# LoRA stage of the MoE kernel: residual moved into the base weight, output step moved to ScalarE, steps and tail reordered across engines

A Trainium2 kernel in raw Bass, reviewed for correctness before it was run.

## The reference

~~~python
import numpy as np
import jax
import jax.numpy as jnp
def _softmax(x, axis=-1):
    return jax.nn.softmax(x, axis=axis)
def _gelu(x):
    return jax.nn.gelu(x, approximate=True)
def _silu(x):
    return jax.nn.silu(x)
def _sigmoid(x):
    return jax.nn.sigmoid(x)
def _layernorm(x, axis=-1, eps=1e-05):
    m = jnp.mean(x, axis=axis, keepdims=True)
    v = jnp.var(x, axis=axis, keepdims=True)
    return (x - m) / jnp.sqrt(v + eps)
def _scatter_add(tgt, idx, src, axis=0):
    return tgt.at[idx].add(src)
def _segment_sum(src, seg, n):
    return jax.ops.segment_sum(src, seg, n)
kernel_name = 'mk_cond_resid_d2_seqx_r8_a81c6f'
def setup_inputs(seed: int=0):
    np.random.seed(seed)
    _w = jnp.asarray
    def _rec_inputs():
        import jax
        import jax.numpy as jnp
        _rk = jax.random.key(seed)
        x = 7.22e-05 + 1 * jax.random.normal(jax.random.fold_in(_rk, 1), (128, 32, 128), jnp.float32)
        _lenS = 32 - jax.random.randint(jax.random.fold_in(_rk, 7), (128,), 0, max(1, 32 // 4) + 1, jnp.int32)
        _lenS2 = 32 - jax.random.randint(jax.random.fold_in(_rk, 8), (128,), 0, max(1, 32 // 4) + 1, jnp.int32)
        cond_8 = -0.104238 + 1.01173 * jax.random.normal(jax.random.fold_in(_rk, 11), (128, 8), jnp.float32)
        return (x, cond_8)
    x, cond_8 = _rec_inputs()
    def _L0_cond_setup():
        import jax, jax.numpy as jnp
        import numpy as np
        TOP_K = 2
        NUM_MOE_LAYERS = 12
        def _gemma_mlp(x, gate_w, up_w, down_w):
            g = jnp.einsum('bsh,hi->bsi', x, gate_w)
            u = jnp.einsum('bsh,hi->bsi', x, up_w)
            return jnp.einsum('bsi,ih->bsh', jax.nn.gelu(g, approximate=True) * u, down_w)
        key = jax.random.key(seed)
        ks = jax.random.split(key, 8)
        B, S, H, I, E = (32, 32, 128, 512, 8)
        std = 0.02
        return {'x': jax.random.normal(ks[0], (B, S, H), jnp.float32), 'router_logits': jax.random.normal(ks[1], (B, E), jnp.float32), 'skill_gate': jax.random.normal(ks[2], (E, H, I), jnp.float32) * std, 'skill_up': jax.random.normal(ks[3], (E, H, I), jnp.float32) * std, 'skill_down': jax.random.normal(ks[4], (E, I, H), jnp.float32) * std, 'shared_gate': jax.random.normal(ks[5], (H, I), jnp.float32) * std, 'shared_up': jax.random.normal(ks[6], (H, I), jnp.float32) * std, 'shared_down': jax.random.normal(ks[7], (I, H), jnp.float32) * std}
    _L0_cond_all = _L0_cond_setup()
    _L0_cond_in = {k: v for k, v in _L0_cond_all.items() if k in ('skill_gate', 'skill_up', 'skill_down', 'shared_gate', 'shared_up', 'shared_down')}
    del _L0_cond_all
    def _L1_cond_setup():
        import jax, jax.numpy as jnp
        import numpy as np
        R = 16
        ALPHA = 32.0
        SCALING = ALPHA / R
        key = jax.random.key(seed)
        ks = jax.random.split(key, 6)
        B, T, C, O, E = (16, 1500, 128, 128, 8)
        x = jax.random.normal(ks[0], (B, T, C), dtype=jnp.float32)
        w = jax.random.uniform(ks[1], (B, E), dtype=jnp.float32)
        W_base = jax.random.normal(ks[2], (O, C), dtype=jnp.float32) * 0.02
        b_base = jax.random.normal(ks[3], (O,), dtype=jnp.float32) * 0.02
        As = jax.random.normal(ks[4], (E, R, C), dtype=jnp.float32) * 0.02
        Bs = jax.random.normal(ks[5], (E, O, R), dtype=jnp.float32) * 0.02
        return {'x': x, 'w': w, 'W_base': W_base, 'b_base': b_base, 'As': As, 'Bs': Bs}
    _L1_cond_all = _L1_cond_setup()
    _L1_cond_in = {k: v for k, v in _L1_cond_all.items() if k in ('W_base', 'b_base', 'As', 'Bs')}
    del _L1_cond_all
    return {'x': x, 'cond_8': cond_8, 'L0_cond_skill_gate': _L0_cond_in['skill_gate'], 'L0_cond_skill_up': _L0_cond_in['skill_up'], 'L0_cond_skill_down': _L0_cond_in['skill_down'], 'L0_cond_shared_gate': _L0_cond_in['shared_gate'], 'L0_cond_shared_up': _L0_cond_in['shared_up'], 'L0_cond_shared_down': _L0_cond_in['shared_down'], 'L1_cond_W_base': _L1_cond_in['W_base'], 'L1_cond_b_base': _L1_cond_in['b_base'], 'L1_cond_As': _L1_cond_in['As'], 'L1_cond_Bs': _L1_cond_in['Bs']}
def reference(x, cond_8, L0_cond_skill_gate, L0_cond_skill_up, L0_cond_skill_down, L0_cond_shared_gate, L0_cond_shared_up, L0_cond_shared_down, L1_cond_W_base, L1_cond_b_base, L1_cond_As, L1_cond_Bs):
    import jax
    import jax.numpy as jnp
    def _L0_cond_ref(x, router_logits, skill_gate, skill_up, skill_down, shared_gate, shared_up, shared_down):
        import jax, jax.numpy as jnp
        import numpy as np
        TOP_K = 2
        NUM_MOE_LAYERS = 12
        def _gemma_mlp(x, gate_w, up_w, down_w):
            g = jnp.einsum('bsh,hi->bsi', x, gate_w)
            u = jnp.einsum('bsh,hi->bsi', x, up_w)
            return jnp.einsum('bsi,ih->bsh', jax.nn.gelu(g, approximate=True) * u, down_w)
        B = x.shape[0]
        E = skill_gate.shape[0]
        rw = jax.nn.softmax(router_logits.astype(jnp.float32), axis=-1)
        w, sel = jax.lax.top_k(rw, TOP_K)
        w = w / w.sum(axis=-1, keepdims=True)
        w = w.astype(x.dtype)
        scale = 1.0 / NUM_MOE_LAYERS
        w = scale * w + (1.0 - scale) * jax.lax.stop_gradient(w)
        dense_w = jnp.zeros((B, E), x.dtype).at[jnp.arange(B)[:, None], sel].add(w)
        def step(acc, params):
            g, u, d, we = params
            return (acc + we[:, None, None] * _gemma_mlp(x, g, u, d), None)
        out, _ = jax.lax.scan(step, jnp.zeros_like(x), (skill_gate, skill_up, skill_down, dense_w.T))
        out = out + _gemma_mlp(x, shared_gate, shared_up, shared_down)
        return out
    def _L1_cond_ref(x, w, W_base, b_base, As, Bs):
        import jax, jax.numpy as jnp
        import numpy as np
        R = 16
        ALPHA = 32.0
        SCALING = ALPHA / R
        out = jnp.einsum('btc,oc->bto', x, W_base) + b_base
        h = jnp.einsum('btc,erc->bter', x, As)
        lora = jnp.einsum('bter,eor,be->bto', h, Bs, w)
        return out + lora * SCALING
    x = x + _L0_cond_ref(x, cond_8, L0_cond_skill_gate, L0_cond_skill_up, L0_cond_skill_down, L0_cond_shared_gate, L0_cond_shared_up, L0_cond_shared_down)
    x = x + _L1_cond_ref(x, cond_8, L1_cond_W_base, L1_cond_b_base, L1_cond_As, L1_cond_Bs)
    return x
_drawn_inputs = setup_inputs
def setup_inputs(seed=0):
    import zlib
    import numpy as np
    out = dict(_drawn_inputs(seed))
    spreads = {}
    factors = {'L0_cond_skill_gate': 6.34,
     'L0_cond_skill_up': 6.284,
     'L0_cond_skill_down': 6.271,
     'L0_cond_shared_gate': 4.733,
     'L0_cond_shared_up': 4.652,
     'L0_cond_shared_down': 4.648,
     'L1_cond_b_base': 9.89}
    for name, (base, spread) in spreads.items():
        noise = np.random.default_rng([zlib.crc32(name.encode()), seed]).standard_normal(out[name].shape)
        drawn = base * np.exp(spread * noise) if base else spread * noise
        out[name] = jnp.asarray(drawn.astype(out[name].dtype))
    for name, factor in factors.items():
        out[name] = (out[name] * factor).astype(out[name].dtype)
    return out
~~~

## The kernel before

This version passed the check below.

~~~python
from contextlib import ExitStack
import numpy as np
import concourse.bass as bass
from concourse import mybir
P = 128
B, S, H, I = 128, 32, 128, 512
E, K = 8, 2
R, LORA_SCALE = 16, 2.0
NUM_MOE_LAYERS = 12
T = 16
N = T * S
TILES = B // T
UNITS = (K * B + E * (T - 1)) // T
SLOTS = UNITS * T
NB = I // P
FIRST = 2
LAST = TILES - FIRST
ALL = TILES + UNITS
GU = 2 * I
WC = GU + NB * H
X_EARLY = 3
NC = 3
CH = WC // NC
C_TRI, C_ID, C_ONE, C_IOTA, C_K16, C_TRI8, C_B, C_END = np.cumsum(
    [0, P, P, P, SLOTS, E, E * E, 1]).tolist()
def constants():
    c = np.zeros((P, C_END), np.float32)
    i = np.arange(P)
    c[:, C_TRI:C_ID] = i[:, None] < i[None, :]
    c[:, C_ID:C_ONE] = np.eye(P)
    c[:, C_ONE:C_IOTA] = 1.0
    c[:, C_IOTA:C_K16] = np.arange(SLOTS)
    c[:, C_K16:C_TRI8] = T * np.arange(E)
    e = np.arange(E)
    c[:, C_TRI8:C_B] = (e[None, :] < e[:, None]).reshape(1, -1)
    c[:, C_B] = i
    return c
def moe_lora_kernel(nc, xT, cond, condT, skill_w, shared_w, lora_w, bias, const, outT):
    f32, f32r = mybir.dt.float32, mybir.dt.float32r
    i32, u32 = mybir.dt.int32, mybir.dt.uint32
    ALU, ACT, AX = mybir.AluOpType, mybir.ActivationFunctionType, mybir.AxisListType
    ENG = mybir.EngineType
    ds = bass.ds
    with ExitStack() as ctx:
        def sb(name, shape, dt=f32):
            return ctx.enter_context(nc.sbuf_tensor(name, shape, dt))
        def bank(name):
            return ctx.enter_context(nc.psum_tensor(name, [P, N], f32))
        def sem(name):
            return ctx.enter_context(nc.semaphore(name))
        acc = sb("acc", [P, B * S])
        x_hl = sb("x_hl", [P, B, 2, S], f32r)
        y = sb("y", [P, SLOTS * S])
        w_raw = [sb(f"w_raw{i}", [P, WC]) for i in range(2)]
        w_hi = [sb(f"w_hi{i}", [P, WC], f32r) for i in range(2)]
        w_lo = [sb(f"w_lo{i}", [P, WC], f32r) for i in range(2)]
        sh_hi = sb("sh_hi", [P, WC], f32r)
        sh_lo = sb("sh_lo", [P, WC], f32r)
        xg = [sb(f"xg{i}", [P, 2, N], f32r) for i in range(2)]
        g = [sb(f"g{i}", [P, N]) for i in range(2)]
        a_hi = [sb(f"a_hi{j}", [P, N], f32r) for j in range(NB)]
        a_lo = [sb(f"a_lo{j}", [P, N], f32r) for j in range(NB)]
        lora_raw = sb("lora_raw", [P, 3 * P])
        lora_hi = sb("lora_hi", [P, 3 * P], f32r)
        lora_lo = sb("lora_lo", [P, 3 * P], f32r)
        bias_sb = sb("bias_sb", [P, 1])
        cond_er = sb("cond_er", [P, B])
        z_hi = [sb(f"z_hi{i}", [P, N], f32r) for i in range(2)]
        z_lo = [sb(f"z_lo{i}", [P, N], f32r) for i in range(2)]
        h_hi = sb("h_hi", [P, N], f32r)
        h_lo = sb("h_lo", [P, N], f32r)
        pair, *out_sb = (w_raw[0][:, i * N:(i + 1) * N] for i in range(3))
        const_sb = sb("const_sb", [P, C_END])
        logits = sb("logits", [P, E])
        negmax = sb("negmax", [P, 2])
        expd = sb("expd", [P, E])
        expsum = sb("expsum", [P, 2])
        probs = sb("probs", [P, E])
        top = sb("top", [P, 8])
        top_i = sb("top_i", [P, 8], u32)
        top_f = sb("top_f", [P, K])
        hot = sb("hot", [P, K, E])
        chosen = sb("chosen", [P, E])
        topsum = sb("topsum", [P, 2])
        wn = sb("wn", [P, 3, K])
        w_rep = sb("w_rep", [P, 2, K, P], f32r)
        b_rep = sb("b_rep", [P, P], f32r)
        pos_rep = sb("pos_rep", [P, K, P], f32r)
        ident = sb("ident", [P, P], f32r)
        more = sb("more", [P, E, E])
        tiles_of = sb("tiles_of", [P, E])
        before = sb("before", [P, E, E])
        start = sb("start", [P, E])
        place = sb("place", [P, E])
        place_k = sb("place_k", [P, K, E])
        pos = sb("pos", [P, K])
        past = sb("past", [1, UNITS, E - 1])
        expert_f = sb("expert_f", [1, UNITS])
        at_slot = sb("at_slot", [P, K, SLOTS], f32r)
        w_slot = sb("w_slot", [P, SLOTS])
        expert_i = sb("expert_i", [1, 32], i32)
        slot_i = sb("slot_i", [1, SLOTS], i32)
        pos_i = sb("pos_i", [1, B, K], i32)
        G = [bank("G0"), bank("G1")]
        U = [bank("U0"), bank("U1")]
        D = [bank("D0"), bank("D1")]
        HB, OB = bank("HB"), bank("OB")
        cond_in, const_in = sem("cond_in"), sem("const_in")
        shared_in, x0_in = sem("shared_in"), sem("x0_in")
        shared_down_in = sem("shared_down_in")
        x_in = [sem(f"x{t}_in") for t in range(1, TILES)]
        lora_in, bias_in, cond_er_in = sem("lora_in"), sem("bias_in"), sem("cond_er_in")
        raw_in = [sem("raw0_in"), sem("raw1_in")]
        negmax_ready, exp_done = sem("negmax_ready"), sem("exp_done")
        chosen_ready, counts_done = sem("chosen_ready"), sem("counts_done")
        rep_ready = sem("rep_ready")
        expert_ready, slots_ready = sem("expert_ready"), sem("slots_ready")
        tables_done, tables_ready = sem("tables_done"), sem("tables_ready")
        sh_hi_done, sh_lo_done = sem("sh_hi_done"), sem("sh_lo_done")
        x_hi_done, x0_lo_done, x_lo_done = sem("x_hi_done"), sem("x0_lo_done"), sem("x_lo_done")
        lora_hi_done, lora_split = sem("lora_hi_done"), sem("lora_split")
        whi_done, wlo_done = sem("whi_done"), sem("wlo_done")
        gathered = sem("gathered")
        gate_done, up_done, down_done = sem("gate_done"), sem("up_done"), sem("down_done")
        gelu_done, mul_done = sem("gelu_done"), sem("mul_done")
        ahi_done, alo_done = sem("ahi_done"), sem("alo_done")
        y_done = sem("y_done")
        pair_done, pairs_added = sem("pair_done"), sem("pairs_added")
        zhi_done, zlo_done = sem("zhi_done"), sem("zlo_done")
        h_done, hw_done = sem("h_done"), sem("hw_done")
        hhi_done, hlo_done = sem("hhi_done"), sem("hlo_done")
        o_done, out_ready = sem("o_done"), sem("out_ready")
        stored = [sem("stored0"), sem("stored1")]
        dve_step = sem("dve_step")
        block = ctx.enter_context(nc.Block())
        LORA_ORDER = [*range(FIRST, TILES - 1), 0, 1, TILES - 1]
        TAIL = {
            5: ((xg[0][:, 0, :], xg[0][:, 1, :]), G, (a_hi[0][:], a_lo[0][:])),
            6: ((xg[1][:, 0, :], xg[1][:, 1, :]), U, (a_hi[1][:], a_lo[1][:])),
            7: ((z_hi[1][:], z_lo[1][:]), (D[1], D[0]), (a_hi[2][:], a_lo[2][:])),
        }
        def cols(t, n=N):
            return ds(t * n, n)
        def half(r):
            return r // 2 if isinstance(r, int) else r >> 1
        @block.sync
        def _(sp):
            sp.dma_start(logits[:], cond).then_inc(cond_in, 16)
            sp.dma_start(const_sb[:], const).then_inc(const_in, 16)
            sp.dma_start(w_raw[1][:, 0:GU], shared_w[:, 0:GU]).then_inc(shared_in, 16)
            sp.dma_start(acc[:, 0:N], xT[:, 0:N]).then_inc(x0_in, 16)
            sp.dma_start(w_raw[1][:, GU:], shared_w[:, GU:]).then_inc(shared_down_in, 16)
            for t in range(1, TILES):
                sp.dma_start(acc[:, t * N:(t + 1) * N], xT[:, t * N:(t + 1) * N]).then_inc(x_in[t - 1], 16)
            def fetch(r, par, reused):
                e = sp.value_load(expert_i[0:1, ds(r, 1)], min_val=0, max_val=E - 1)
                if reused:
                    sp.wait_ge(wlo_done, NC * (r - 1))
                sp.dma_start(w_raw[par][:], skill_w[ds(e, 1)].rearrange("e p c -> p (e c)")
                             ).then_inc(raw_in[par], 16)
            sp.wait_ge(expert_ready, 1)
            fetch(0, 0, False)
            sp.wait_ge(sh_hi_done, NC)
            sp.wait_ge(sh_lo_done, NC)
            fetch(1, 1, False)
            sp.dma_start(lora_raw[:], lora_w).then_inc(lora_in, 16)
            sp.dma_start(bias_sb[:], bias).then_inc(bias_in, 16)
            for r in range(R):
                sp.dma_start(cond_er[r:P:R, :], condT).then_inc(cond_er_in, 16)
            with sp.Fori(2, UNITS - 2, 2) as r:
                fetch(r, 0, True)
                fetch(r + 1, 1, True)
            fetch(UNITS - 1, (UNITS - 1) % 2, True)
            for n, t in enumerate(LORA_ORDER):
                sp.wait_ge(out_ready, n + 1)
                sp.dma_start(outT[:, t * N:(t + 1) * N], out_sb[n % 2]).then_inc(stored[n % 2], 16)
            sp.wait_ge(stored[0], 16 * (TILES // 2))
            sp.wait_ge(stored[1], 16 * (TILES // 2))
        @block.tensor
        def _(pe):
            def product(out, lhs, rhs, start, stop):
                pe.matmul(out, lhs[0], rhs[0], start=start, stop=False)
                pe.matmul(out, lhs[0], rhs[1], start=False, stop=False)
                return pe.matmul(out, lhs[1], rhs[0], start=False, stop=stop)
            def down(v, par, j, w):
                pe.wait_ge(alo_done, NB * v + j + 1)
                c = slice(GU + j * H, GU + (j + 1) * H)
                last = product(D[par][:], (w[0][:, c], w[1][:, c]), (a_hi[j][:], a_lo[j][:]),
                               start=j == 0, stop=j == NB - 1)
                if j == NB - 1:
                    last.then_inc(down_done, 1)
            def unit(v, par, this, before, t=None, after_step=()):
                w = (w_hi[par], w_lo[par]) if this == "r" else (sh_hi, sh_lo)
                w_before = (w_hi[1 - par], w_lo[1 - par]) if before == "r" else (sh_hi, sh_lo)
                if this == "r":
                    r = v - FIRST
                    rhs = (xg[par][:, 0, :], xg[par][:, 1, :])
                    pe.wait_ge(gathered, r + 1)
                else:
                    rhs = tuple(x_hl[:, ds(t * T, T), k, :] for k in range(2))
                for j in range(NB):
                    q = NB * v + j
                    first = isinstance(v, int) and q < 2
                    if j % 2 == 0 and this == "r":
                        pe.wait_ge(wlo_done, NC * r + (1 if j == 0 else NC))
                    if j % 2 == 0 and isinstance(v, int) and v == 0:
                        pe.wait_ge(sh_lo_done, 1 if j == 0 else NC)
                    if not first:
                        pe.wait_ge(gelu_done, q - 1)
                    c = 2 * j * P
                    product(G[j % 2][:], (w[0][:, c:c + P], w[1][:, c:c + P]), rhs, True, True
                            ).then_inc(gate_done, 1)
                    if not first:
                        pe.wait_ge(alo_done, q - 1)
                    c += P
                    product(U[j % 2][:], (w[0][:, c:c + P], w[1][:, c:c + P]), rhs, True, True
                            ).then_inc(up_done, 1)
                    if j < 2:
                        if before is not None:
                            down(v - 1, 1 - par, j + 2, w_before)
                    else:
                        if j == 2 and not (isinstance(v, int) and v < 2):
                            pe.wait_ge(y_done, v - 1)
                        down(v, par, j - 2, w)
                    for k, f, args in after_step:
                        if k == j:
                            f(*args)
            lora = [(lora_hi[:, k * P:(k + 1) * P], lora_lo[:, k * P:(k + 1) * P]) for k in range(3)]
            def lora_in_products(n, z, banks, reused=False):
                pe.wait_ge(zlo_done, n + 1)
                if reused:
                    pe.wait_ge(hlo_done, n)
                    pe.wait_ge(out_ready, n)
                product(banks[0][:], lora[0], z, True, True).then_inc(h_done, 1)
                product(banks[1][:], lora[1], z, True, False)
            def lora_out_product(n, h, banks):
                pe.wait_ge(hlo_done, n + 1)
                product(banks[1][:], lora[2], h, False, True).then_inc(o_done, 1)
            pe.wait_ge(const_in, 16)
            pe.wait_ge(chosen_ready, 1)
            pe.matmul(HB[:, 0:E], const_sb[:, C_TRI:C_ID], chosen[:], start=True, stop=True)
            pe.matmul(HB[:, E:2 * E], const_sb[:, C_ONE:C_IOTA], chosen[:], start=True, stop=True
                      ).then_inc(counts_done, 1)
            def table_products():
                pe.wait_ge(slots_ready, 1)
                pe.wait_ge(rep_ready, 2)
                for k in range(K):
                    for part in range(2):
                        pe.matmul(OB[:, 0:SLOTS], w_rep[:, part, k, :], at_slot[:, k, :],
                                  start=k + part == 0, stop=k + part == K)
                for k in range(K):
                    pe.matmul(HB[:, 0:SLOTS], b_rep[:], at_slot[:, k, :], start=k == 0, stop=k == K - 1)
                for k in range(K):
                    last = pe.matmul(D[1][:, k * B:(k + 1) * B], pos_rep[:, k, :], ident[:],
                                     start=True, stop=True)
                last.then_inc(tables_done, 1)
            pe.wait_ge(x_hi_done, 1)
            pe.wait_ge(x0_lo_done, 1)
            unit(0, 0, "s", None, t=0, after_step=[(2, table_products, ())])
            pe.wait_ge(x_hi_done, 2)
            pe.wait_ge(x_lo_done, 1)
            pe.wait_ge(tables_ready, 1)
            unit(1, 1, "s", "s", t=1)
            unit(2, 0, "r", "s")
            with pe.Fori(3, 22, 2) as v:
                unit(v, 1, "r", "r")
                unit(v + 1, 0, "r", "r")
            unit(23, 1, "r", "r")
            unit(24, 0, "r", "r")
            unit(25, 1, "s", "r", t=2)
            def lora_steps(v, par, start=False):
                n = v - 26
                steps = [(3, lora_in_products, (n, z_parts(par), (HB, OB), not start))]
                if not start:
                    steps.append((2, lora_out_product, (n - 1, (h_hi[:], h_lo[:]), (HB, OB))))
                return steps
            def z_parts(par):
                return z_hi[par][:], z_lo[par][:]
            pe.wait_ge(lora_split, 1)
            unit(26, 0, "s", "s", t=3, after_step=lora_steps(26, 0, start=True))
            with pe.Fori(27, 28, 2) as v:
                unit(v, 1, "s", "s", t=v - 23, after_step=lora_steps(v, 1))
                unit(v + 1, 0, "s", "s", t=v - 22, after_step=lora_steps(v + 1, 0))
            unit(29, 1, "s", "s", t=6, after_step=lora_steps(29, 1))
            unit(30, 0, "s", "s", t=7, after_step=lora_steps(30, 0))
            down(30, 0, 2, (sh_hi, sh_lo))
            down(30, 0, 3, (sh_hi, sh_lo))
            lora_in_products(5, *TAIL[5][0:2])
            lora_in_products(6, *TAIL[6][0:2])
            lora_out_product(4, (h_hi[:], h_lo[:]), (HB, OB))
            lora_out_product(5, TAIL[5][2], TAIL[5][1])
            lora_out_product(6, TAIL[6][2], TAIL[6][1])
            lora_in_products(7, *TAIL[7][0:2])
            lora_out_product(7, TAIL[7][2], TAIL[7][1])
        @block.scalar
        def _(act):
            act.wait_ge(negmax_ready, 1)
            act.activation(expd[:], logits[:], ACT.Exp, bias=negmax[:, 1:2], scale=1.0,
                           accum_out=expsum[:, 0:1]).then_inc(exp_done, 1)
            def split_x(t):
                act.wait_ge(x0_in if t == 0 else x_in[t - 1], 16)
                act.activation(x_hl[:, t * T:(t + 1) * T, 0, :],
                               acc[:, t * N:(t + 1) * N].rearrange("p (b s) -> p b s", s=S), ACT.Copy
                               ).then_inc(x_hi_done, 1)
            for k in range(NC):
                act.wait_ge(shared_down_in if k == NC - 1 else shared_in, 16)
                c = slice(k * CH, (k + 1) * CH)
                act.activation(sh_hi[:, c], w_raw[1][:, c], ACT.Copy).then_inc(sh_hi_done, 1)
                if k == 0:
                    split_x(0)
            for t in range(1, X_EARLY):
                split_x(t)
            def unit(v, par, nxt=False, after_step=()):
                for j in range(NB):
                    q = NB * v + j
                    first = isinstance(v, int) and q < 2
                    act.wait_ge(gate_done, q + 1)
                    if not first:
                        act.wait_ge(mul_done, q - 1)
                    act.activation(g[j % 2][:], G[j % 2][:], ACT.Gelu_apprx_tanh).then_inc(gelu_done, 1)
                    if nxt and j < NC:
                        if j == 0:
                            r = v + 1 - FIRST
                            act.wait_ge(raw_in[1 - par], 16 * half(r) + 16)
                        c = slice(j * CH, (j + 1) * CH)
                        act.activation(w_hi[1 - par][:, c], w_raw[1 - par][:, c], ACT.Copy
                                       ).then_inc(whi_done, 1)
                    act.wait_ge(mul_done, q + 1)
                    act.activation(a_hi[j][:], U[j % 2][:], ACT.Copy).then_inc(ahi_done, 1)
                    for k, f, args in after_step:
                        if k == j:
                            f(*args)
            def split_z(n, t, out, reused=False):
                if isinstance(t, int) and t < FIRST:
                    act.wait_ge(pairs_added, LAST + t + 1)
                else:
                    act.wait_ge(y_done, t + UNITS + 1)
                if reused:
                    act.wait_ge(o_done, n - 1)
                act.activation(out, acc[:, cols(t)], ACT.Copy).then_inc(zhi_done, 1)
            def split_h(n, out, h_bank, reused=False):
                act.wait_ge(hw_done, n + 1)
                if reused:
                    act.wait_ge(o_done, n)
                act.activation(out, h_bank[:], ACT.Copy).then_inc(hhi_done, 1)
            def lora_steps(v, par, start=False, reused=True):
                n = v - 26
                steps = [(1, split_z, (n, v - 24, z_hi[par][:], reused))]
                if not start:
                    steps.append((0, split_h, (n - 1, h_hi[:], HB, reused)))
                return steps
            unit(0, 0, after_step=[(j, split_x, (X_EARLY + j,)) for j in range(NB)])
            for t in range(X_EARLY + NB, TILES):
                split_x(t)
            act.wait_ge(lora_in, 16)
            act.activation(lora_hi[:], lora_raw[:], ACT.Copy).then_inc(lora_hi_done, 1)
            unit(1, 1, nxt=True)
            unit(2, 0, nxt=True)
            with act.Fori(3, 22, 2) as v:
                unit(v, 1, nxt=True)
                unit(v + 1, 0, nxt=True)
            unit(23, 1, nxt=True)
            unit(24, 0)
            unit(25, 1)
            unit(26, 0, after_step=lora_steps(26, 0, start=True, reused=False))
            unit(27, 1, after_step=lora_steps(27, 1, reused=False))
            unit(28, 0, after_step=lora_steps(28, 0))
            unit(29, 1, after_step=lora_steps(29, 1))
            unit(30, 0, after_step=lora_steps(30, 0) + [
                (2, split_z, (5, 0, TAIL[5][0][0])), (3, split_z, (6, 1, TAIL[6][0][0]))])
            split_h(4, h_hi[:], HB, True)
            split_z(7, 7, TAIL[7][0][0], False)
            for n in (5, 6, 7):
                split_h(n, TAIL[n][2][0], TAIL[n][1][0])
        @block.vector
        def _(dve):
            count = [0]
            def step(instruction):
                count[0] += 1
                instruction.then_inc(dve_step, 1)
                return count[0]
            def seen(n):
                dve.wait_ge(dve_step, n)
            dve.wait_ge(cond_in, 16)
            seen(step(dve.reduce_max(negmax[:, 0:1], logits[:], AX.X)))
            dve.tensor_scalar(negmax[:, 1:2], negmax[:, 0:1], -1.0, None, ALU.mult).then_inc(negmax_ready, 1)
            dve.wait_ge(exp_done, 1)
            seen(step(dve.reciprocal(expsum[:, 1:2], expsum[:, 0:1])))
            seen(step(dve.tensor_scalar(probs[:], expd[:], expsum[:, 1:2], None, ALU.mult)))
            seen(step(dve.max(top[:], probs[:])))
            found = step(dve.max_index(top_i[:], top[:], probs[:]))
            summed = step(dve.tensor_tensor(topsum[:, 0:1], top[:, 0:1], top[:, 1:2], ALU.add))
            seen(found)
            index = step(dve.tensor_copy(top_f[:], top_i[:, 0:K]))
            seen(summed)
            inverted = step(dve.reciprocal(topsum[:, 1:2], topsum[:, 0:1]))
            dve.wait_ge(const_in, 16)
            seen(index)
            marked = step(dve.tensor_tensor(
                hot[:], const_sb[:, C_IOTA:C_IOTA + E].unsqueeze(1).to_broadcast([P, K, E]),
                top_f[:].unsqueeze(2).to_broadcast([P, K, E]), ALU.is_equal))
            seen(inverted)
            normal = step(dve.tensor_scalar(wn[:, 0, :], top[:, 0:K], topsum[:, 1:2], None, ALU.mult))
            seen(marked)
            dve.tensor_tensor(chosen[:], hot[:, 0, :], hot[:, 1, :], ALU.add).then_inc(chosen_ready, 1)
            seen(normal)
            scale = 1.0 / NUM_MOE_LAYERS
            partly = step(dve.tensor_scalar(wn[:, 1, :], wn[:, 0, :], 1.0 - scale, None, ALU.mult))
            def split_shared(k):
                dve.wait_ge(sh_hi_done, k + 1)
                c = slice(k * CH, (k + 1) * CH)
                dve.tensor_tensor(sh_lo[:, c], w_raw[1][:, c], sh_hi[:, c].bitcast(f32), ALU.subtract
                                  ).then_inc(sh_lo_done, 1)
            split_shared(0)
            dve.wait_ge(x_hi_done, 1)
            dve.tensor_tensor(x_hl[:, 0:T, 1, :], acc[:, 0:N].rearrange("p (b s) -> p b s", s=S),
                              x_hl[:, 0:T, 0, :].bitcast(f32), ALU.subtract).then_inc(x0_lo_done, 1)
            dve.wait_ge(counts_done, 1)
            compared = step(dve.tensor_tensor(
                more[:], HB[:, E:2 * E].unsqueeze(2).to_broadcast([P, E, E]),
                const_sb[:, C_K16:C_TRI8].unsqueeze(1).to_broadcast([P, E, E]), ALU.is_gt))
            seen(partly)
            mixed = step(dve.scalar_tensor_tensor(wn[:, 2, :], wn[:, 0, :], scale, wn[:, 1, :], ALU.mult, ALU.add))
            seen(compared)
            counted = step(dve.reduce_sum(tiles_of[:], more[:], AX.X))
            seen(mixed)
            w_all = wn[:, 2, :].unsqueeze(2).to_broadcast([P, K, P])
            spread = step(dve.tensor_copy(w_rep[:, 0], w_all))
            seen(counted)
            masked = step(dve.tensor_tensor(
                before[:], const_sb[:, C_TRI8:C_B].rearrange("p (e f) -> p e f", f=E),
                tiles_of[:].unsqueeze(1).to_broadcast([P, E, E]), ALU.mult))
            split_shared(1)
            seen(masked)
            started = step(dve.reduce_sum(start[:], before[:], AX.X))
            seen(spread)
            dve.tensor_tensor(w_rep[:, 1], w_all, w_rep[:, 0].bitcast(f32), ALU.subtract).then_inc(rep_ready, 1)
            seen(started)
            seen(step(dve.scalar_tensor_tensor(place[:], start[:], float(T), HB[:, 0:E], ALU.mult, ALU.add)))
            seen(step(dve.tensor_tensor(place_k[:], hot[:], place[:].unsqueeze(1).to_broadcast([P, K, E]), ALU.mult)))
            placed = step(dve.reduce_sum(pos[:], place_k[:], AX.X))
            split_shared(2)
            seen(placed)
            for k in range(K):
                dve.tensor_scalar(at_slot[:, k, :], const_sb[:, C_IOTA:C_K16], pos[:, k:k + 1], None, ALU.is_equal)
            dve.tensor_copy(pos_rep[:], pos[:].unsqueeze(2).to_broadcast([P, K, P])).then_inc(slots_ready, 1)
            seen(step(dve.tensor_tensor(
                past[:], const_sb[0:1, C_IOTA:C_IOTA + UNITS].unsqueeze(2).to_broadcast([1, UNITS, E - 1]),
                start[0:1, 1:E].unsqueeze(1).to_broadcast([1, UNITS, E - 1]), ALU.is_ge)))
            seen(step(dve.reduce_sum(expert_f[:], past[:], AX.X)))
            dve.tensor_copy(expert_i[:, 0:UNITS], expert_f[:]).then_inc(expert_ready, 1)
            def slot_tables():
                dve.wait_ge(tables_done, 1)
                dve.tensor_scalar(slot_i[:], HB[0:1, 0:SLOTS], float(2 * S), None, ALU.mult)
                dve.tensor_scalar(pos_i[:].rearrange("p b k -> p k b"),
                                  D[1][0:1, 0:K * B].rearrange("p (k b) -> p k b", k=K),
                                  float(S), None, ALU.mult).then_inc(tables_ready, 1)
                dve.tensor_copy(w_slot[:], OB[:, 0:SLOTS]).then_inc(dve_step, 1)
            def split_weights(r, par, k):
                dve.wait_ge(whi_done, NC * r + k + 1)
                c = slice(k * CH, (k + 1) * CH)
                dve.tensor_tensor(w_lo[par][:, c], w_raw[par][:, c], w_hi[par][:, c].bitcast(f32),
                                  ALU.subtract).then_inc(wlo_done, 1)
            def unit(v, par, between=(), after_step=()):
                for j in range(NB):
                    q = NB * v + j
                    dve.wait_ge(gelu_done, q + 1)
                    dve.wait_ge(up_done, q + 1)
                    dve.tensor_tensor(U[j % 2][:], g[j % 2][:], U[j % 2][:], ALU.mult).then_inc(mul_done, 1)
                    for k, f, args in between:
                        if k == j:
                            f(*args)
                    dve.wait_ge(ahi_done, q + 1)
                    dve.tensor_tensor(a_lo[j][:], U[j % 2][:], a_hi[j][:].bitcast(f32), ALU.subtract
                                      ).then_inc(alo_done, 1)
                    for k, f, args in after_step:
                        if k == j:
                            f(*args)
            def finish_routed(v, par, r):
                dve.wait_ge(down_done, v + 1)
                dve.tensor_tensor(y[:, cols(r)].rearrange("p (b s) -> p b s", s=S),
                                  D[par][:].rearrange("p (b s) -> p b s", s=S),
                                  w_slot[:, ds(r * T, T)].unsqueeze(2).to_broadcast([P, T, S]),
                                  ALU.mult).then_inc(y_done, 1)
            def finish_shared(v, par, t):
                dve.wait_ge(down_done, v + 1)
                if not (isinstance(v, int) and v < FIRST):
                    dve.wait_ge(pairs_added, t - FIRST + 1)
                dve.tensor_tensor(acc[:, cols(t)], D[par][:], acc[:, cols(t)], ALU.add).then_inc(y_done, 1)
            def split_z(n, t, out, z_high):
                dve.wait_ge(zhi_done, n + 1)
                dve.tensor_tensor(out, acc[:, cols(t)], z_high.bitcast(f32), ALU.subtract
                                  ).then_inc(zlo_done, 1)
            def weigh_h(n, t, h_bank):
                dve.wait_ge(h_done, n + 1)
                dve.tensor_tensor(h_bank[:].rearrange("p (b s) -> p b s", s=S),
                                  h_bank[:].rearrange("p (b s) -> p b s", s=S),
                                  cond_er[:, ds(t * T, T)].unsqueeze(2).to_broadcast([P, T, S]),
                                  ALU.mult).then_inc(hw_done, 1)
            def split_h(n, out, h_high, h_bank):
                dve.wait_ge(hhi_done, n + 1)
                dve.tensor_tensor(out, h_bank[:], h_high.bitcast(f32), ALU.subtract).then_inc(hlo_done, 1)
            def output(n, t, par, o_bank, reused=True):
                dve.wait_ge(o_done, n + 1)
                if reused:
                    dve.wait_ge(stored[par], 16 * half(n))
                dve.scalar_tensor_tensor(out_sb[par], o_bank[:], bias_sb[:, 0:1], acc[:, cols(t)],
                                         ALU.add, ALU.add).then_inc(out_ready, 1)
            def split_steps(r, par):
                return [(k, split_weights, (r, par, k)) for k in range(NC)]
            def routed(v, par, before=finish_routed):
                t = v - 1 - (FIRST if before is finish_routed else 0)
                unit(v, par, split_steps(v + 1 - FIRST, 1 - par) + [(3, before, (v - 1, 1 - par, t))])
            unit(0, 0)
            slot_tables()
            routed(1, 1, finish_shared)
            seen(count[0] + 1)
            routed(2, 0, finish_shared)
            with dve.Fori(3, 22, 2) as v:
                routed(v, 1)
                routed(v + 1, 0)
            routed(23, 1)
            dve.wait_ge(lora_hi_done, 1)
            dve.tensor_tensor(lora_lo[:], lora_raw[:], lora_hi[:].bitcast(f32), ALU.subtract).then_inc(lora_split, 1)
            dve.wait_ge(cond_er_in, 16 * R)
            dve.tensor_scalar(cond_er[:], cond_er[:], LORA_SCALE, None, ALU.mult).then_inc(dve_step, 1)
            dve.wait_ge(bias_in, 16)
            unit(24, 0, [(2, finish_routed, (23, 1, 21))])
            unit(25, 1, [(2, finish_routed, (24, 0, 22))])
            seen(count[0] + 2)
            def lora_steps(v, par, reused=True):
                n, t = v - 26, v - 24
                return dict(
                    between=[(0, weigh_h, (n - 1, t - 1, HB)),
                             (2, split_z, (n, t, z_lo[par][:], z_hi[par][:])),
                             (3, output, (n - 1, t - 1, 1 - par, OB, reused))],
                    after_step=[(0, split_h, (n - 1, h_lo[:], h_hi[:], HB)),
                                (1, finish_shared, (v - 1, 1 - par, t))])
            unit(26, 0, between=[(2, split_z, (0, 2, z_lo[0][:], z_hi[0][:]))],
                 after_step=[(1, finish_shared, (25, 1, 2))])
            unit(27, 1, **lora_steps(27, 1, reused=False))
            unit(28, 0, **lora_steps(28, 0, reused=False))
            unit(29, 1, **lora_steps(29, 1))
            last = lora_steps(30, 0)
            last["after_step"] += [(2, split_z, (5, 0, TAIL[5][0][1], TAIL[5][0][0])),
                                   (3, split_z, (6, 1, TAIL[6][0][1], TAIL[6][0][0]))]
            unit(30, 0, **last)
            weigh_h(4, 6, HB)
            finish_shared(30, 0, 7)
            split_h(4, h_lo[:], h_hi[:], HB)
            split_z(7, 7, TAIL[7][0][1], TAIL[7][0][0])
            weigh_h(5, 0, TAIL[5][1][0])
            weigh_h(6, 1, TAIL[6][1][0])
            split_h(5, TAIL[5][2][1], TAIL[5][2][0], TAIL[5][1][0])
            output(4, 6, 0, OB)
            split_h(6, TAIL[6][2][1], TAIL[6][2][0], TAIL[6][1][0])
            weigh_h(7, 7, TAIL[7][1][0])
            output(5, 0, 1, TAIL[5][1][1])
            split_h(7, TAIL[7][2][1], TAIL[7][2][0], TAIL[7][1][0])
            output(6, 1, 0, TAIL[6][1][1])
            output(7, 7, 1, TAIL[7][1][1])
        @block.gpsimd
        def _(pool):
            pool.wait_ge(const_in, 16)
            pool.tensor_copy(b_rep[:], const_sb[:, C_B:C_B + 1].to_broadcast([P, P]))
            pool.tensor_copy(ident[:], const_sb[:, C_ID:C_ONE]).then_inc(rep_ready, 1)
            for t in range(1, TILES):
                pool.wait_ge(x_hi_done, t + 1)
                pool.tensor_tensor(x_hl[:, t * T:(t + 1) * T, 1, :],
                                   acc[:, t * N:(t + 1) * N].rearrange("p (b s) -> p b s", s=S),
                                   x_hl[:, t * T:(t + 1) * T, 0, :].bitcast(f32), ALU.subtract
                                   ).then_inc(x_lo_done, 1)
            pool.wait_ge(tables_ready, 1)
            pool.wait_ge(x0_lo_done, 1)
            pool.wait_ge(x_lo_done, TILES - 1)
            def gather(r, par, early=False):
                if not early:
                    pool.wait_ge(up_done, NB * (r + FIRST - 1))
                _, rows = nc.values_load_multi_w_load_instructions(
                    slot_i[0:1, ds(r * T, T)], engines=[ENG.Pool], min_val=0, max_val=(B - 1) * 2 * S,
                    skip_runtime_bounds_check_because="the slots hold 64 times a batch row's number")
                flat = x_hl[:].rearrange("p b k s -> p (b k s)")
                for i in range(T):
                    last = pool.tensor_copy(xg[par][:, :, i * S:(i + 1) * S],
                                            flat[:, ds(rows[i], 2 * S)].rearrange("p (k s) -> p k s", s=S))
                last.then_inc(gathered, 1)
            gather(0, 0, early=True)
            gather(1, 1, early=True)
            with pool.Fori(2, UNITS - 2, 2) as r:
                gather(r, 0)
                gather(r + 1, 1)
            gather(UNITS - 1, (UNITS - 1) % 2)
            def combine(t, before):
                flat = pos_i[:].rearrange("p b k -> p (b k)")
                for h in range(2):
                    _, at = nc.values_load_multi_w_load_instructions(
                        flat[0:1, ds(t * K * T + h * T, T)], engines=[ENG.Pool],
                        min_val=0, max_val=(SLOTS - 1) * S,
                        skip_runtime_bounds_check_because="the positions are 32 times a slot's number")
                    for i in range(T // 2):
                        c = (h * T // 2 + i) * S
                        last = pool.tensor_tensor(pair[:, c:c + S], y[:, ds(at[2 * i], S)],
                                                  y[:, ds(at[2 * i + 1], S)], ALU.add)
                last.then_inc(pair_done, 1)
                pool.wait_ge(pair_done, before + 1)
                pool.tensor_tensor(acc[:, cols(t)], acc[:, cols(t)], pair, ALU.add
                                   ).then_inc(pairs_added, 1)
                pool.wait_ge(pairs_added, before + 1)
            pool.wait_ge(y_done, FIRST + UNITS)
            with pool.Fori(FIRST, TILES) as t:
                combine(t, t - FIRST)
            with pool.Fori(0, FIRST) as t:
                combine(t, t + LAST)
_OUT = "out_dram"
def kernel(**inputs):
    import concourse.bacc as bacc
    from concourse.bass_utils import run_bass_kernel_spmd
    x = np.asarray(inputs["x"])
    cond = np.asarray(inputs["cond_8"])
    def packed(gate, up, down):
        lead = gate.shape[:-2]
        gate = gate.reshape(*lead, H, NB, 1, P)
        up = up.reshape(*lead, H, NB, 1, P)
        both = np.concatenate([gate, up], axis=-2).reshape(*lead, H, GU)
        down = np.moveaxis(down.reshape(*lead, NB, P, H), -3, -2).reshape(*lead, P, NB * H)
        return np.ascontiguousarray(np.concatenate([both, down], axis=-1))
    a = {n: np.asarray(v) for n, v in inputs.items()}
    arrays = {
        "xT": np.ascontiguousarray(x.reshape(B * S, H).T),
        "cond": np.ascontiguousarray(cond),
        "condT": np.ascontiguousarray(cond.T),
        "skill_w": packed(a["L0_cond_skill_gate"], a["L0_cond_skill_up"], a["L0_cond_skill_down"]),
        "shared_w": packed(a["L0_cond_shared_gate"], a["L0_cond_shared_up"], a["L0_cond_shared_down"]),
        "lora_w": np.ascontiguousarray(np.concatenate([
            a["L1_cond_As"].reshape(E * R, H).T,
            a["L1_cond_W_base"].T,
            a["L1_cond_Bs"].transpose(0, 2, 1).reshape(E * R, H)], axis=1)),
        "bias": np.ascontiguousarray(a["L1_cond_b_base"].reshape(H, 1)),
        "const": constants(),
    }
    nc = bacc.Bacc("TRN2", target_bir_lowering=False, num_devices=1)
    aps = {n: nc.dram_tensor(n, v.shape, mybir.dt.from_np(v.dtype), kind="ExternalInput").ap()
           for n, v in arrays.items()}
    outT = nc.dram_tensor(_OUT, (H, B * S), mybir.dt.float32, kind="ExternalOutput").ap()
    moe_lora_kernel(nc, **aps, outT=outT)
    result = run_bass_kernel_spmd(nc, [arrays], core_ids=[0]).results[0][_OUT]
    return np.ascontiguousarray(np.asarray(result).T).reshape(B, S, H)
~~~

## The change

The change takes work off VectorE in the last units. An identity is added to `W_base` before the hi/lo split, so the matmul itself carries the residual and ScalarE can finish each output tile with one biased `Identity` activation. The LoRA steps move earlier inside the units, and the tail is reordered so that TensorE starts LoRA step 5 (tile 0) before the last down product. GpSimd combines tiles 0 and 1 before tile 7, and it loads its positions before it waits for the routed results.

~~~diff
--- before.py
+++ after.py
@@ -117,9 +117,9 @@
         expert_ready, slots_ready = sem("expert_ready"), sem("slots_ready")
         tables_done, tables_ready = sem("tables_done"), sem("tables_ready")
         sh_hi_done, sh_lo_done = sem("sh_hi_done"), sem("sh_lo_done")
         x_hi_done, x0_lo_done, x_lo_done = sem("x_hi_done"), sem("x0_lo_done"), sem("x_lo_done")
-        lora_hi_done, lora_split = sem("lora_hi_done"), sem("lora_split")
+        lora_ready, lora_hi_done, lora_split = sem("lora_ready"), sem("lora_hi_done"), sem("lora_split")
         whi_done, wlo_done = sem("whi_done"), sem("wlo_done")
         gathered = sem("gathered")
         gate_done, up_done, down_done = sem("gate_done"), sem("up_done"), sem("down_done")
         gelu_done, mul_done = sem("gelu_done"), sem("mul_done")
@@ -271,9 +271,9 @@
             def lora_steps(v, par, start=False):
                 n = v - 26
                 steps = [(3, lora_in_products, (n, z_parts(par), (HB, OB), not start))]
                 if not start:
-                    steps.append((2, lora_out_product, (n - 1, (h_hi[:], h_lo[:]), (HB, OB))))
+                    steps.append((1, lora_out_product, (n - 1, (h_hi[:], h_lo[:]), (HB, OB))))
                 return steps
             def z_parts(par):
                 return z_hi[par][:], z_lo[par][:]
             pe.wait_ge(lora_split, 1)
@@ -283,15 +283,16 @@
                 unit(v + 1, 0, "s", "s", t=v - 22, after_step=lora_steps(v + 1, 0))
             unit(29, 1, "s", "s", t=6, after_step=lora_steps(29, 1))
             unit(30, 0, "s", "s", t=7, after_step=lora_steps(30, 0))
             down(30, 0, 2, (sh_hi, sh_lo))
+            pe.wait_ge(gelu_done, NB * ALL)
+            lora_in_products(5, *TAIL[5][0:2])
             down(30, 0, 3, (sh_hi, sh_lo))
-            lora_in_products(5, *TAIL[5][0:2])
             lora_in_products(6, *TAIL[6][0:2])
             lora_out_product(4, (h_hi[:], h_lo[:]), (HB, OB))
+            lora_in_products(7, *TAIL[7][0:2])
             lora_out_product(5, TAIL[5][2], TAIL[5][1])
             lora_out_product(6, TAIL[6][2], TAIL[6][1])
-            lora_in_products(7, *TAIL[7][0:2])
             lora_out_product(7, TAIL[7][2], TAIL[7][1])
         @block.scalar
         def _(act):
             act.wait_ge(negmax_ready, 1)
@@ -309,9 +310,9 @@
                 if k == 0:
                     split_x(0)
             for t in range(1, X_EARLY):
                 split_x(t)
-            def unit(v, par, nxt=False, after_step=()):
+            def unit(v, par, nxt=False, between=(), after_step=()):
                 for j in range(NB):
                     q = NB * v + j
                     first = isinstance(v, int) and q < 2
                     act.wait_ge(gate_done, q + 1)
@@ -324,16 +325,19 @@
                             act.wait_ge(raw_in[1 - par], 16 * half(r) + 16)
                         c = slice(j * CH, (j + 1) * CH)
                         act.activation(w_hi[1 - par][:, c], w_raw[1 - par][:, c], ACT.Copy
                                        ).then_inc(whi_done, 1)
+                    for k, f, args in between:
+                        if k == j:
+                            f(*args)
                     act.wait_ge(mul_done, q + 1)
                     act.activation(a_hi[j][:], U[j % 2][:], ACT.Copy).then_inc(ahi_done, 1)
                     for k, f, args in after_step:
                         if k == j:
                             f(*args)
             def split_z(n, t, out, reused=False):
                 if isinstance(t, int) and t < FIRST:
-                    act.wait_ge(pairs_added, LAST + t + 1)
+                    act.wait_ge(pairs_added, LAST + t)
                 else:
                     act.wait_ge(y_done, t + UNITS + 1)
                 if reused:
                     act.wait_ge(o_done, n - 1)
@@ -342,37 +346,49 @@
                 act.wait_ge(hw_done, n + 1)
                 if reused:
                     act.wait_ge(o_done, n)
                 act.activation(out, h_bank[:], ACT.Copy).then_inc(hhi_done, 1)
-            def lora_steps(v, par, start=False, reused=True):
+            def output(n, par, o_bank, reused=True):
+                act.wait_ge(o_done, n + 1)
+                if reused:
+                    act.wait_ge(stored[par], 16 * half(n))
+                act.activation(out_sb[par], o_bank[:], ACT.Identity, bias=bias_sb[:, 0:1], scale=1.0
+                               ).then_inc(out_ready, 1)
+            def lora_steps(v, par):
                 n = v - 26
-                steps = [(1, split_z, (n, v - 24, z_hi[par][:], reused))]
-                if not start:
-                    steps.append((0, split_h, (n - 1, h_hi[:], HB, reused)))
-                return steps
+                between = []
+                if n > 0:
+                    between = [(0, split_h, (n - 1, h_hi[:], HB, n > 1)),
+                               (2, output, (n - 1, 1 - par, OB, n > 2))]
+                return dict(between=between,
+                            after_step=[(1, split_z, (n, v - 24, z_hi[par][:], n > 1))])
             unit(0, 0, after_step=[(j, split_x, (X_EARLY + j,)) for j in range(NB)])
             for t in range(X_EARLY + NB, TILES):
                 split_x(t)
-            act.wait_ge(lora_in, 16)
-            act.activation(lora_hi[:], lora_raw[:], ACT.Copy).then_inc(lora_hi_done, 1)
             unit(1, 1, nxt=True)
             unit(2, 0, nxt=True)
             with act.Fori(3, 22, 2) as v:
                 unit(v, 1, nxt=True)
                 unit(v + 1, 0, nxt=True)
             unit(23, 1, nxt=True)
+            act.wait_ge(lora_ready, 1)
+            act.activation(lora_hi[:], lora_raw[:], ACT.Copy).then_inc(lora_hi_done, 1)
             unit(24, 0)
             unit(25, 1)
-            unit(26, 0, after_step=lora_steps(26, 0, start=True, reused=False))
-            unit(27, 1, after_step=lora_steps(27, 1, reused=False))
-            unit(28, 0, after_step=lora_steps(28, 0))
-            unit(29, 1, after_step=lora_steps(29, 1))
-            unit(30, 0, after_step=lora_steps(30, 0) + [
-                (2, split_z, (5, 0, TAIL[5][0][0])), (3, split_z, (6, 1, TAIL[6][0][0]))])
+            act.wait_ge(bias_in, 16)
+            for v in range(26, 30):
+                unit(v, v % 2, **lora_steps(v, v % 2))
+            last = lora_steps(30, 0)
+            last["after_step"] += [(2, split_z, (5, 0, TAIL[5][0][0])), (3, split_z, (6, 1, TAIL[6][0][0]))]
+            unit(30, 0, **last)
             split_h(4, h_hi[:], HB, True)
-            split_z(7, 7, TAIL[7][0][0], False)
+            split_z(7, 7, TAIL[7][0][0])
+            split_h(5, TAIL[5][2][0], TAIL[5][1][0])
+            split_h(6, TAIL[6][2][0], TAIL[6][1][0])
+            output(4, 0, OB)
+            split_h(7, TAIL[7][2][0], TAIL[7][1][0])
             for n in (5, 6, 7):
-                split_h(n, TAIL[n][2][0], TAIL[n][1][0])
+                output(n, n % 2, TAIL[n][1][1])
         @block.vector
         def _(dve):
             count = [0]
             def step(instruction):
@@ -484,9 +500,9 @@
                                   ALU.mult).then_inc(y_done, 1)
             def finish_shared(v, par, t):
                 dve.wait_ge(down_done, v + 1)
                 if not (isinstance(v, int) and v < FIRST):
-                    dve.wait_ge(pairs_added, t - FIRST + 1)
+                    dve.wait_ge(pairs_added, TILES if t == TILES - 1 else t - FIRST + 1)
                 dve.tensor_tensor(acc[:, cols(t)], D[par][:], acc[:, cols(t)], ALU.add).then_inc(y_done, 1)
             def split_z(n, t, out, z_high):
                 dve.wait_ge(zhi_done, n + 1)
                 dve.tensor_tensor(out, acc[:, cols(t)], z_high.bitcast(f32), ALU.subtract
@@ -499,14 +515,8 @@
                                   ALU.mult).then_inc(hw_done, 1)
             def split_h(n, out, h_high, h_bank):
                 dve.wait_ge(hhi_done, n + 1)
                 dve.tensor_tensor(out, h_bank[:], h_high.bitcast(f32), ALU.subtract).then_inc(hlo_done, 1)
-            def output(n, t, par, o_bank, reused=True):
-                dve.wait_ge(o_done, n + 1)
-                if reused:
-                    dve.wait_ge(stored[par], 16 * half(n))
-                dve.scalar_tensor_tensor(out_sb[par], o_bank[:], bias_sb[:, 0:1], acc[:, cols(t)],
-                                         ALU.add, ALU.add).then_inc(out_ready, 1)
             def split_steps(r, par):
                 return [(k, split_weights, (r, par, k)) for k in range(NC)]
             def routed(v, par, before=finish_routed):
                 t = v - 1 - (FIRST if before is finish_routed else 0)
@@ -519,47 +529,41 @@
             with dve.Fori(3, 22, 2) as v:
                 routed(v, 1)
                 routed(v + 1, 0)
             routed(23, 1)
+            dve.wait_ge(lora_in, 16)
+            dve.tensor_tensor(lora_raw[:, P:2 * P], lora_raw[:, P:2 * P], const_sb[:, C_ID:C_ONE], ALU.add
+                              ).then_inc(lora_ready, 1)
             dve.wait_ge(lora_hi_done, 1)
             dve.tensor_tensor(lora_lo[:], lora_raw[:], lora_hi[:].bitcast(f32), ALU.subtract).then_inc(lora_split, 1)
             dve.wait_ge(cond_er_in, 16 * R)
             dve.tensor_scalar(cond_er[:], cond_er[:], LORA_SCALE, None, ALU.mult).then_inc(dve_step, 1)
-            dve.wait_ge(bias_in, 16)
-            unit(24, 0, [(2, finish_routed, (23, 1, 21))])
-            unit(25, 1, [(2, finish_routed, (24, 0, 22))])
+            unit(24, 0, [(1, finish_routed, (23, 1, 21))])
+            unit(25, 1, [(1, finish_routed, (24, 0, 22))])
             seen(count[0] + 2)
-            def lora_steps(v, par, reused=True):
+            def lora_steps(v, par):
                 n, t = v - 26, v - 24
+                before = [(0, split_h, (n - 1, h_lo[:], h_hi[:], HB))] if n > 0 else []
                 return dict(
-                    between=[(0, weigh_h, (n - 1, t - 1, HB)),
-                             (2, split_z, (n, t, z_lo[par][:], z_hi[par][:])),
-                             (3, output, (n - 1, t - 1, 1 - par, OB, reused))],
-                    after_step=[(0, split_h, (n - 1, h_lo[:], h_hi[:], HB)),
-                                (1, finish_shared, (v - 1, 1 - par, t))])
-            unit(26, 0, between=[(2, split_z, (0, 2, z_lo[0][:], z_hi[0][:]))],
-                 after_step=[(1, finish_shared, (25, 1, 2))])
-            unit(27, 1, **lora_steps(27, 1, reused=False))
-            unit(28, 0, **lora_steps(28, 0, reused=False))
-            unit(29, 1, **lora_steps(29, 1))
+                    between=before + [(1, finish_shared, (v - 1, 1 - par, t)),
+                                      (2, split_z, (n, t, z_lo[par][:], z_hi[par][:]))],
+                    after_step=[(3, weigh_h, (n, t, HB))])
+            for v in range(26, 30):
+                unit(v, v % 2, **lora_steps(v, v % 2))
             last = lora_steps(30, 0)
-            last["after_step"] += [(2, split_z, (5, 0, TAIL[5][0][1], TAIL[5][0][0])),
-                                   (3, split_z, (6, 1, TAIL[6][0][1], TAIL[6][0][0]))]
+            last["between"] += [(3, split_z, (6, 1, TAIL[6][0][1], TAIL[6][0][0]))]
+            last["after_step"] = [(2, split_z, (5, 0, TAIL[5][0][1], TAIL[5][0][0])),
+                                  *last["after_step"]]
             unit(30, 0, **last)
-            weigh_h(4, 6, HB)
             finish_shared(30, 0, 7)
             split_h(4, h_lo[:], h_hi[:], HB)
+            weigh_h(5, 0, TAIL[5][1][0])
             split_z(7, 7, TAIL[7][0][1], TAIL[7][0][0])
-            weigh_h(5, 0, TAIL[5][1][0])
             weigh_h(6, 1, TAIL[6][1][0])
             split_h(5, TAIL[5][2][1], TAIL[5][2][0], TAIL[5][1][0])
-            output(4, 6, 0, OB)
+            weigh_h(7, 7, TAIL[7][1][0])
             split_h(6, TAIL[6][2][1], TAIL[6][2][0], TAIL[6][1][0])
-            weigh_h(7, 7, TAIL[7][1][0])
-            output(5, 0, 1, TAIL[5][1][1])
             split_h(7, TAIL[7][2][1], TAIL[7][2][0], TAIL[7][1][0])
-            output(6, 1, 0, TAIL[6][1][1])
-            output(7, 7, 1, TAIL[7][1][1])
         @block.gpsimd
         def _(pool):
             pool.wait_ge(const_in, 16)
             pool.tensor_copy(b_rep[:], const_sb[:, C_B:C_B + 1].to_broadcast([P, P]))
@@ -596,8 +600,10 @@
                     _, at = nc.values_load_multi_w_load_instructions(
                         flat[0:1, ds(t * K * T + h * T, T)], engines=[ENG.Pool],
                         min_val=0, max_val=(SLOTS - 1) * S,
                         skip_runtime_bounds_check_because="the positions are 32 times a slot's number")
+                    if h == 0:
+                        pool.wait_ge(y_done, FIRST + UNITS)
                     for i in range(T // 2):
                         c = (h * T // 2 + i) * S
                         last = pool.tensor_tensor(pair[:, c:c + S], y[:, ds(at[2 * i], S)],
                                                   y[:, ds(at[2 * i + 1], S)], ALU.add)
@@ -605,13 +611,13 @@
                 pool.wait_ge(pair_done, before + 1)
                 pool.tensor_tensor(acc[:, cols(t)], acc[:, cols(t)], pair, ALU.add
                                    ).then_inc(pairs_added, 1)
                 pool.wait_ge(pairs_added, before + 1)
-            pool.wait_ge(y_done, FIRST + UNITS)
-            with pool.Fori(FIRST, TILES) as t:
+            with pool.Fori(FIRST, TILES - 1) as t:
                 combine(t, t - FIRST)
             with pool.Fori(0, FIRST) as t:
-                combine(t, t + LAST)
+                combine(t, t + LAST - 1)
+            combine(TILES - 1, TILES - 1)
 _OUT = "out_dram"
 def kernel(**inputs):
     import concourse.bacc as bacc
     from concourse.bass_utils import run_bass_kernel_spmd
~~~

## The check

The check is the build for the chip, then a run in the instruction-level simulator with its race detector on. The run must end, and the outputs must be finite and agree with the reference within bounds. The ways it can end:

A. it passes
B. a data race: two accesses to the same memory (SBUF, PSUM or DRAM) that nothing orders, a PSUM bank conflict among them
C. a semaphore race: a wait that different increments can meet, or an increment or clear that is not ordered with a wait and can change what the wait sees
D. deadlock or hang: instructions wait on each other for ever, whether the build finds the cycle, the simulator stops, or the run times out
E. NaN or inf turns up in an output or on the way
F. wrong values: finite, but they differ from the reference by more than the check allows
G. a read of memory that was never written or still holds another tile's data, or an access out of bounds
H. the build refuses the kernel: no space, an operand or instruction that the hardware rules do not allow, or a check of the builder such as low-precision accumulation
I. the chip stops the program with an error

## The review, before the run

**Folded residual.** `lora_raw[:, P:2 * P]` holds `W_base.T`, laid out c by o, so adding `const_sb[:, C_ID:C_ONE]` yields z + Wz. VectorE waits `lora_in` 16 and raises `lora_ready`. ScalarE then writes `lora_hi`, and VectorE rereads `lora_raw` only after `lora_hi_done`. That chain also covers VectorE's own read after write. The hi/lo split leaves roughly fp32 error on the residual. `bias_in` is now awaited by ScalarE, the engine that reads the bias.

**Combine order.** Tiles run 2..6, 0, 1, 7 with `before` = 0..4, 5, 6, 7, so `pairs_added` reaches 1..8.
- `finish_shared` waits t-1 for t = 2..6 and 8 for t = 7.
- ScalarE `split_z` waits `LAST + t`, which is 6 and 7 for tiles 0 and 1.
- The `y_done` 25 wait still precedes the first write of `pair` and the first read of `y`. The earlier register loads touch only `pos_i`, covered by `tables_ready`.

**Steady units 26..30, n = v-26.**
- `finish_shared(v-1)` now sits before a_lo of j=1 and needs `down_done` v. TensorE's last down product of v-1 needs only `alo_done` 4v, reached in the previous unit.
- The z chain is `y_done` t+24, `zhi_done`, `zlo_done`, then the input products after j=3.
- `weigh_h(n)` runs after j=3. ScalarE `split_h` at j=0 of the next unit waits `hw_done`, and VectorE `split_h` waits `hhi_done`. `lora_out_product` after j=1 then waits `hlo_done`. None of these needs a later TensorE step.
- ScalarE `output` at j=2 needs `o_done` n, issued after j=1. Input products for n wait `out_ready` n before rewriting OB and `hlo_done` n before rewriting HB.
- Reuse of `z_hi` is held by `o_done` n-1, and reuse of `h_hi` by `o_done`.

**Output buffers.** Output m uses `out_sb[m % 2]` and, from m = 2, waits `stored` 16*(m//2): 16, 16, 32, 32, 48, 48. The buffers overlay `w_raw[0]`, last read while splitting r=22 in unit 23, long before output 0 in unit 27.

**Tail, the place of least trust.** LoRA step 5's input products (tile 0) overwrite G before the last down product, so `alo_done` 124 no longer protects G. The new `pe.wait_ge(gelu_done, NB * ALL)` waits 4*31 = 124, the last gelu read of G[1]. The U banks are written after `down(30,0,3)`, which waits `alo_done` 124. D[1] and D[0] wait `zlo_done` 8, which follows `finish_shared(30)` through `y_done` 31 and `zhi_done` 8.

VectorE does `split_z(6)` before its a_lo of j=3 and waits `zhi_done` 7. ScalarE supplies it after its own a_hi of j=3, which needs only the `mul_done` already raised. There is no cycle.

The count orders agree:
- h products are 4, 5, 6, 7 and so are the weighings.
- ScalarE and VectorE both split h as 4, 5, 6, 7.
- z splits are 4, 5, 6, 7 on both, with z 7 after `y_done` 31.
- Output products are 4, 5, 6, 7. `output(4)` precedes `split_h(7)` on ScalarE, and TensorE issues output product 4 without needing h 7.

`a_hi[0..2]` are rewritten after `h_done` 6, 7 and 8, each behind the down product that read them. `z_hi[1]` is rewritten after ScalarE waited `o_done` 4. `xg` was last read in units 23 and 24.

**Accumulation.** D[0] stays open across LoRA step 5's input products, but those start groups only in G[0] and G[1]. The Trainium skill's PSUM page says a starting matmul clears bits only in its own bank, so the partial sum survives.

**Build.** `Identity` takes a [128,1] bias. The Trainium skill's ScalarE page lists identity as filler in every table set. Static `combine(TILES - 1, TILES - 1)` loads registers as `gather(0, 0)` already does. One more semaphore stays below the 256 on the core, of which some are reserved.

Chances: A 89%, B 4%, C 1%, D 2%, E 0.5%, F 1.5%, G 0.5%, H 1%, I 0.5%.

Forecast: A

## The result

The version passed the check.

## Why

The version passed, so the changed orderings and the new arithmetic held in the simulator. The reasons below come from the code. Every altered variant named here is not run.

**The residual in the weight.** `lora_raw[:, P:2 * P]` holds `W_base.T`, so adding `const_sb[:, C_ID:C_ONE]` makes the base product give z + Wz. `output` therefore no longer reads `acc`. The chain is `lora_in` on VectorE, `lora_ready` to ScalarE, then `lora_hi_done` back to VectorE, which rereads `lora_raw` only then. Adding the identity to either other third of `lora_raw` would have altered the LoRA factors and lost the residual.

**Combine order.** GpSimd takes tiles 2 to 6, then 0, 1 and 7, so `pairs_added` is 1 to 5 for the first group and 6, 7, 8 for the rest. ScalarE waits `LAST + t`, which is 6 and 7. VectorE waits `TILES if t == TILES - 1 else t - FIRST + 1`. The old expression gives 6 for tile 7. VectorE could then have updated tile 7 of `acc` while GpSimd's own update of it was unordered, which is a race.

**Bank G in the tail.** LoRA step 5's input products (tile 0) write `G[0]` and `G[1]` before the last down product. At that point TensorE's highest `alo_done` wait is 123, from `down(30, 0, 2, ...)`. The `zlo_done` 6 wait follows ScalarE's work at j = 2, so it says nothing of the gelu at j = 3, which reads `G[1]`. `pe.wait_ge(gelu_done, NB * ALL)` waits 4 * 31 = 124 and closes this. Without it, TensorE and ScalarE would touch `G[1]` with nothing between them.

**Tail order across engines.** In code order VectorE has `weigh_h(7, ...)` before `split_h(6, ...)`, and TensorE now has `lora_in_products(7, ...)` before `lora_out_product(6, ...)`. VectorE waits at the weighing for `h_done` 8, which TensorE raises without needing `hlo_done` 7. Had TensorE kept its old order, it would have stood at output product 6 waiting for `hlo_done` 7, while VectorE stood at the weighing before that split, waiting for `h_done` 8. That is a deadlock.

**Banks HB and OB in the steady units.** VectorE weighs HB after `h_done`, ScalarE reads it after `hw_done`, VectorE reads it after `hhi_done`, and TensorE rewrites it after `hlo_done` n. ScalarE reads OB after `o_done`, and TensorE rewrites it after `out_ready` n. `output` stands at j = 2 and its product is issued after j = 1, so the wait at j = 3 can be met.

**Output buffers.** `act.wait_ge(stored[par], 16 * half(n))` asks for 16, 16, 32, 32, 48, 48 for outputs 2 to 7, one completed store for each earlier use of the buffer.

The result does not show the size of the remaining error, how close it is to the bound, or whether the reordering saves time.

## On a chip

A simulator pass does not show how the chip rounds the `f32r` products, on which the folded residual now depends, nor whether the new order is faster; nothing shown settles either. By the code, each changed hand-over of a PSUM bank between engines goes through a semaphore, so no new bank collision is expected, but a run on a chip is not shown.

## The review in hindsight

The forecast was right. The deciding step was in the tail: the review saw that "`alo_done` 124 no longer protects G" and matched the new wait against it, "4*31 = 124, the last gelu read of G[1]". It then gave the order of h products, weighings, splits and output products, kind by kind. Each kind would keep that order in the crossed variant too, so those lists alone do not rule out the hang; the place of `lora_in_products(7, ...)` ahead of `lora_out_product(6, ...)` removes that crossing.

The arithmetic was closed lightly as well. "The hi/lo split leaves roughly fp32 error on the residual" is an assertion: the review did not work out how the rounding of 1 + w and the dropped lo-by-lo product compare with the earlier fp32 add of `acc`. The pass shows that the total error is within the check's bounds; no margin was derived.

## What to carry to other kernels

When a product is moved ahead of another, list the waits that used to stand before it and ask which of them protected its output bank; here the kernel now awaits the gelu read by name.
When steps are reordered on several engines, write each engine's order with all kinds of step in one list, put the lists side by side and look for a pair that is crossed.
When a loop's order changes behind a counting semaphore, recompute the wait value for every consumer, the last one included.
